# A change to a kernel

A Trainium2 kernel in Tile for eight cores. Each change is traced through the code before it is run; then its result is given, and at the end why.

## The inputs

From the reference program:

~~~python
kernel_name = 'mk_conv_preact_d2_conv_nchw32_r4_a6f6dc'
_drawn_inputs = setup_float32
def setup_float32(seed: int=0):
    np.random.seed(seed)
    _w = jnp.asarray
    def _rec_inputs():
        import jax
        import jax.numpy as jnp
        _gk = jax.random.key(0)
        x = -0.0003482 + 1 * jax.random.normal(jax.random.fold_in(_gk, 1), (16, 32, 48, 48), jnp.float32)
        return x
    x = _rec_inputs()
    def _L0_conv_setup():
        import jax, jax.numpy as jnp
        import numpy as np
        K = 9
        PAD = 4
        N_OUT, C_IN = (32, 32)
        def _gaussian_kernels(weight, k):
            sx, sy = (weight[..., 0], weight[..., 1])
            rad = weight[..., 2] / 180.0 * jnp.pi
            c, s = (jnp.cos(rad), jnp.sin(rad))
            sx2, sy2 = (sx * sx, sy * sy)
            a = c * c * sx2 + s * s * sy2
            b = c * s * (sx2 - sy2)
            d = s * s * sx2 + c * c * sy2
            det = a * d - b * b
            ia, ib, id_ = (d / det, -b / det, a / det)
            ax = jnp.arange(k, dtype=jnp.float32) - k // 2
            xx = ax[None, :]
            yy = ax[:, None]
            q = ia[..., None, None] * (xx * xx) + 2.0 * ib[..., None, None] * (xx * yy) + id_[..., None, None] * (yy * yy)
            ker = jnp.exp(-0.5 * q)
            return ker / jnp.sum(ker, axis=(-2, -1), keepdims=True)
        key = jax.random.key(0)
        k1, k2, k3, k4, k5 = jax.random.split(key, 5)
        x = jax.random.normal(k1, (16, C_IN, 48, 48), jnp.float32)
        sx = jax.random.uniform(k2, (N_OUT, C_IN), jnp.float32, 0.2, 4.0)
        sy = jax.random.uniform(k3, (N_OUT, C_IN), jnp.float32, 0.2, 4.0)
        th = jax.random.uniform(k4, (N_OUT, C_IN), jnp.float32, 0.0, 2.0 * np.pi)
        weight = jnp.stack([sx, sy, th], axis=-1)
        bias = jax.random.normal(k5, (N_OUT,), jnp.float32) * 0.01
        return {'x': x, 'weight': weight, 'bias': bias}
    _L0_conv_all = _L0_conv_setup()
    _L0_conv_in = {k: v for k, v in _L0_conv_all.items() if k in ('weight', 'bias')}
    del _L0_conv_all
    def _L1_conv_setup():
        import jax, jax.numpy as jnp
        import numpy as np
        key = jax.random.key(0)
        k1, k2 = jax.random.split(key)
        x = jax.random.normal(k1, (8, 32, 63, 63), dtype=jnp.float32)
        weight = jax.random.normal(k2, (32, 32, 5, 5), dtype=jnp.float32)
        return {'x': x, 'weight': weight}
    _L1_conv_all = _L1_conv_setup()
    _L1_conv_in = {k: v for k, v in _L1_conv_all.items() if k in ('weight',)}
    del _L1_conv_all
    return {'x': x, 'L0_conv_weight': _L0_conv_in['weight'], 'L0_conv_bias': _L0_conv_in['bias'], 'L1_conv_weight': _L1_conv_in['weight']}
def setup_float32(seed=0):
    import zlib
    import numpy as np
    out = dict(_drawn_inputs(seed))
    spreads = {}
    factors = {'L0_conv_bias': 8.0}
    for name, (base, spread) in spreads.items():
        noise = np.random.default_rng([zlib.crc32(name.encode()), seed]).standard_normal(out[name].shape)
        drawn = base * np.exp(spread * noise) if base else spread * noise
        out[name] = jnp.asarray(drawn.astype(out[name].dtype))
    for name, factor in factors.items():
        out[name] = (out[name] * factor).astype(out[name].dtype)
    return out
def setup_inputs():
    return {k: jnp.asarray(v).astype(jnp.bfloat16) for k, v in setup_float32(0).items()}
~~~

## The kernel

This version passes the check below.

~~~python
import math
import numpy as np
from concourse import bass, mybir
from concourse.libnrt import PhysicalAddress, get_dma_mask_from_physical, logical_to_physical_core_id
F32 = mybir.dt.float32
BF = mybir.dt.bfloat16
U32 = mybir.dt.uint32
AF = mybir.ActivationFunctionType
ALU = mybir.AluOpType
EPS = 1e-5
MAGIC = 12582912.0
WARM0, WARM1, WARM2 = 13, 12, 2
PW = 54
C2_SHIFT = [(0, 0), (0, 1), (2, 0), (3, 0)]
C2_BASE = [(0, 3), (1, 2), (1, 0), (0, 1), (1, 4), (0, 0), (2, 3), (2, 1)]
def c2_taps():
    left = {(y, x) for y in range(5) for x in range(5)}
    plan = {}
    for g, (by, bx) in enumerate(C2_BASE):
        for q, (sy, sx) in enumerate(C2_SHIFT):
            t = (by + sy, bx + sx)
            plan[g, q] = t if t in left else None
            left.discard(t)
    assert not left
    return plan
def input_shard_spec():
    return {"x": (("core_a", "core_b", "hbm"), None, None, None)}
def tables():
    p = np.arange(128)
    q, c = p // 32, p % 32
    f = np.zeros((128, 160), np.float32)
    s = f[:, 0:32]
    s[:, 0] = (q + 1.0) ** 2
    s[:, 1] = -(q + 1.0)
    for i in range(4):
        y = i + 1.0
        s[:, 4 + i] = y * y
        s[:, 8 + i] = y
    for B in range(3):
        s[:, 12 + B] = (3.0 * B + q - 4) ** 2
    s[:, 19] = EPS
    f[:, 32:160] = ((c[:, None] // 2) == (c[None, :] // 2)) / 4608.0
    same = c[:, None] == c[None, :]
    back = same & (q[:, None] == 3 - q[None, :])
    pair = (c[:, None] // 2) == (c[None, :] // 2)
    h = np.concatenate([same * 1.0, same * 2.0, back * 1.0, pair * 1.0], axis=1).astype(np.float32)
    h = (h.view(np.uint32) >> 16).astype(np.uint16)
    return np.concatenate([f, np.ascontiguousarray(h).view(np.float32)], axis=1)
def bc(ap, n, axis):
    ap = ap.unsqueeze(axis)
    shape = list(ap.shape)
    shape[axis] = n
    return ap.broadcast_to(shape)
def kernel(tc, ins, outs):
    nc = tc.nc
    x, w1, bias, w2 = ins["x"], ins["L0_conv_weight"], ins["L0_conv_bias"], ins["L1_conv_weight"]
    out = outs[0]
    v, a, pe, gp = nc.vector, nc.scalar, nc.tensor, nc.gpsimd
    ET = mybir.EngineType
    with tc.sbuf_pool(name="sb", bufs=1) as sp, tc.psum_pool(name="ps", bufs=1) as pp:
        T = sp.tile([128, 416], F32, name="T")
        W0 = sp.tile([128, 96], BF, name="W0")
        w2s = sp.tile([32, 800], BF, name="w2s")
        biasb = sp.tile([128, 1], BF, name="biasb")
        L = [sp.tile([128, 12, 48], BF, name=f"L{b}") for b in range(2)]
        R = [sp.tile([128, 2320], BF, name=f"R{b}") for b in range(2)]
        XH = [sp.tile([128, 57, PW], BF, name=f"XH{b}") for b in range(2)]
        XV = [sp.tile([128, 54, PW], BF, name=f"XV{b}") for b in range(2)]
        D0 = [sp.tile([128, 28, PW], BF, name=f"D0{b}") for b in range(2)]
        D2 = [sp.tile([128, 27, PW], BF, name=f"D2{b}") for b in range(2)]
        x1 = [sp.tile([128, 16, 52], BF, name=f"x1{b}") for b in range(2)]
        Q = [sp.tile([128, 55, 52], BF, name=f"Q{b}") for b in range(2)]
        GT = [sp.tile([128, 8, 6, 48], BF, name=f"GT{i}") for i in range(4)]
        Z = sp.tile([128, 288], BF, name="Z")
        biasf = sp.tile([128, 1], F32, name="biasf")
        junk = sp.tile([128, 576], BF, name="junk")
        junkv = sp.tile([128, 576], BF, name="junkv")
        wT = sp.tile([128, 3, 32], BF, name="wT")
        sq = sp.tile([128, 2, 32], F32, name="sq")
        uv = sp.tile([128, 2, 32], F32, name="uv")
        ang = sp.tile([128, 3, 32], F32, name="ang")
        sn = sp.tile([128, 2, 32], F32, name="sn")
        cf = sp.tile([128, 8, 32], F32, name="cf")
        CY = sp.tile([128, 4, 32], F32, name="CY")
        VV = sp.tile([128, 4, 32], F32, name="VV")
        OO = sp.tile([128, 4, 32], F32, name="OO")
        EH = sp.tile([128, 9, 32], F32, name="EH")
        EV = sp.tile([128, 3, 32], F32, name="EV")
        KH = sp.tile([128, 2, 9, 32], BF, name="KH")
        KB = sp.tile([128, 2, 4, 32], BF, name="KB")
        KV = sp.tile([128, 3, 32], BF, name="KV")
        WH = sp.tile([128, 2, 9, 32], BF, name="WH")
        WB = sp.tile([128, 2, 4, 32], BF, name="WB")
        WV = sp.tile([128, 3, 32], BF, name="WV")
        rk = sp.tile([128, 32], BF, name="rk")
        um = sp.tile([128, 288], F32, name="um")
        W2 = sp.tile([128, 8, 32], BF, name="W2")
        S2 = sp.tile([128, 4, 32], F32, name="S2")
        S2t = sp.tile([128, 6, 32], F32, name="S2t")
        W2r = [sp.tile([128, 8, 32], BF, name=f"W2r{b}") for b in range(2)]
        mvA = [sp.tile([128, 12], F32, name=f"mvA{b}") for b in range(2)]
        mvB = [sp.tile([128, 12], F32, name=f"mvB{b}") for b in range(2)]
        uu = [sp.tile([128, 2, 288], F32, name=f"uu{b}") for b in range(2)]
        sumk = pp.tile([128, 160], F32, name="sumk")
        aux = pp.tile([128, 320], F32, name="aux")
        w2p = aux[:, 64:320].rearrange("p (g o) -> p g o", g=8)
        flat = lambda t: t.rearrange("p a b -> p (a b)")
        as3 = lambda t: t.rearrange("p (r w) -> p r w", w=48)
        G = T[:, 32:160]
        S = T[:, 0:32]
        half = T[:, 160:416].bitcast(BF)
        ones, twos, back, pairs = (half[:, 128 * i : 128 * i + 128] for i in range(4))
        tab = nc.inline_tensor(tables())
        def acc(name):
            return pp.tile([128, 288], F32, name=name, tag="acc", bufs=6)
        pm2 = [acc("m2_0"), None]
        def warm(n, first):
            for i in range(n):
                pe.matmul(pm2[0][:], lhsT=Z[:, 0:128], rhs=Z[:], start=first and i == 0, stop=False)
        def load_l(b):
            nc.sync.dma_start(out=flat(L[b][:]), in_=x[b].rearrange("c (g r) w -> g c (r w)", g=4))
        def load_r(b, q):
            nc.sync.dma_start(
                out=R[b][32 * q : 32 * q + 32, 4 - q : 2308 - q], in_=x[b].rearrange("c h w -> c (h w)")
            )
        def square_sum(mv, b):
            a.activation(junk[:], flat(L[b][:]), AF.Square, accum_out=mv[:, 1:2])
        def plain_mm(b):
            for i in range(9):
                pe.matmul(
                    sumk[:, 32 + 64 * b : 96 + 64 * b],
                    lhsT=pairs,
                    rhs=flat(L[b][:])[:, 64 * i : 64 * i + 64],
                    start=i == 0,
                    stop=i == 8,
                )
        def stats_mm(mv, col, n):
            for i in range(n):
                pe.matmul(aux[:, col : col + 2], lhsT=G, rhs=mv[:, 2 * i : 2 * i + 2], start=i == 0, stop=i == n - 1)
        def square_mm(mv, col):
            pe.matmul(aux[:, col + 1 : col + 2], lhsT=G, rhs=mv[:, 1:2], start=True, stop=True)
        def stats_x(b):
            mv = mvA[b]
            v.tensor_scalar(
                junkv[:, 0:64], sumk[:, 32 + 64 * b : 96 + 64 * b], 1.0 / 4608.0, 0.0,
                op0=ALU.mult, op1=ALU.add, accum_out=mv[:, 4:5],
            )
            v.scalar_tensor_tensor(
                mv[:, 6:7], mv[:, 4:5], mv[:, 4:5], S[:, 19:20], op0=ALU.mult, op1=ALU.subtract, reverse1=True
            )
        def stats_dve(mv, col):
            m = aux[:, col : col + 1]
            v.scalar_tensor_tensor(mv[:, 6:7], m, m, S[:, 19:20], op0=ALU.mult, op1=ALU.subtract, reverse1=True)
            v.tensor_copy(mv[:, 4:5], m)
        def stats_act(mv, col):
            a.activation(mv[:, 7:8], aux[:, col + 1 : col + 2], AF.Ln, bias=mv[:, 6:7])
            a.activation(mv[:, 8:9], mv[:, 7:8], AF.Exp, scale=-0.5)
        def norm_shift(b):
            mv = mvA[b]
            v.scalar_tensor_tensor(mv[:, 9:10], mv[:, 4:5], -1.0, mv[:, 8:9], op0=ALU.mult, op1=ALU.mult)
        def norm_x(b, lo, hi, eng):
            mv = mvA[b]
            win = R[b][:]
            win = bass.AP(win.tensor, win.offset + 48 * lo, [list(win.ap[0]), [48, hi - lo], [1, 52]])
            dst = XH[b][:, 4 + lo : 4 + hi, 0:52]
            if eng is a:
                a.activation(dst, win, AF.Identity, scale=mv[:, 8:9], bias=mv[:, 9:10])
            else:
                eng.tensor_scalar(dst, win, mv[:, 8:9], mv[:, 9:10], op0=ALU.mult, op1=ALU.add)
        def pad_cols(b, q, eng):
            f = flat(XH[b][32 * q : 32 * q + 32])
            s = 3 * PW + 52 - q
            eng.memset(f[:, s : s + 49 * PW].rearrange("p (i j) -> p i j", j=PW)[:, :, 0 : PW - 48], 0.0)
        def load_v(b, q):
            src = flat(XH[b][0:32])
            nc.sync.dma_start(
                out=flat(XV[b][32 * q : 32 * q + 32]), in_=src[:, PW * q + 4 : PW * q + 4 + 54 * PW]
            )
        def diff0(b):
            v.tensor_tensor(D0[b][:], XH[b][:, 0:56:2, :], XH[b][:, 1:57:2, :], op=ALU.subtract)
        def diff2(b):
            v.tensor_tensor(D2[b][:], XH[b][:, 2:56:2, :], XH[b][:, 1:55:2, :], op=ALU.subtract)
        pos1 = {dy: (0 if dy == 4 else (dy - 4 if dy > 4 else 8 - dy)) for dy in range(9)}
        tap = lambda bb, dy: WH[:, bb, pos1[dy] if bb else pos1[8 - dy]]
        pair = [{1: 0, 0: 1, 2: 2, 3: 3}, {2: 0, 3: 1, 1: 2, 0: 3}]
        wb = lambda bb, k: WB[:, bb, pair[bb][k]] if k < 4 else tap(bb, 8)
        COL = (0, 5)
        def mm(ps, lhsT, src, row, step, per_g, col, first, last, kk=128):
            for g in range(4):
                r0 = row + per_g * g
                pe.matmul(
                    ps[32 * g : 32 * g + 32, :],
                    lhsT=lhsT[0:kk],
                    rhs=src[0:kk, r0 : r0 + 5 * step + 1 : step, col : col + 48],
                    start=first,
                    stop=last,
                    tile_position=(0, 32 * g),
                )
        def conv_m2(b, bb):
            if b and bb:
                pm2[b] = acc(f"m2_{b}")
            for k in range(5):
                n = k + 5 * (1 - bb)
                mm(pm2[b], wb(bb, k), XH[b], 2 * k + 1, 2, 12, COL[bb], b == 1 and n == 0, n == 9)
        def conv_m13(b, p, ps):
            D = D2[b] if p else D0[b]
            for n, (bb, k) in enumerate([(bb, k) for bb in (0, 1) for k in range(5 - p)]):
                mm(ps, tap(bb, 2 * k + p), D, k, 1, 6, COL[bb], n == 0, False)
            for B in range(3):
                mm(ps, WV[:, B], XV[b], p + 3 * B, 2, 12, 0, False, B == 2, kk=96)
        def pre_evac(b):
            a.activation(um[:], pm2[b][:], AF.Identity, bias=mvA[b][:, 10:11])
            for h in range(2):
                gp.tensor_tensor(as3(uu[b][:, h]), as3(um[:]), L[b][:, h:12:2, :], op=ALU.add)
        def evac1(b, h, ps):
            v.scalar_tensor_tensor(
                x1[b][:, 1 + h : 13 : 2, 1:49],
                as3(ps[:]), 0.0, as3(uu[b][:, h]), op0=ALU.add, op1=ALU.add,
                accum_out=mvB[b][:, 2 * h : 2 * h + 1],
            )
        def pads1(b, h, v):
            t = x1[b][:, 1 + h : 13 : 2, :]
            v.tensor_copy(t[:, :, 0:52:51], t[:, :, 2:4])
            v.tensor_copy(t[:, :, 49:51], t[:, :, 47:45:-1])
            if h == 0:
                v.tensor_copy(x1[b][96:128, 13, :], x1[b][96:128, 11, :])
                v.tensor_copy(x1[b][96:128, 15, :], x1[b][0:32, 3, :])
            else:
                v.tensor_copy(x1[b][0:32, 0, :], x1[b][0:32, 2, :])
                v.tensor_copy(x1[b][96:128, 14, :], x1[b][96:128, 10, :])
        def square1(b, h):
            a.activation(
                as3(junk[:, 0:288]), x1[b][:, 1 + h : 13 : 2, 1:49], AF.Square, accum_out=mvB[b][:, 2 * h + 1 : 2 * h + 2]
            )
        def spread(b, h, q, g, eng):
            sy, sx = C2_SHIFT[q]
            lo, hi = (0 if g == 0 else 1), (16 if g == 3 else 13)
            step = 1
            if h is not None:
                lo, step = (1, 2) if h == 0 else ((0 if g == 0 else 2), 2)
            r0 = 12 * g + 3 - sy
            d = Q[b][32 * q : 32 * q + 32, r0 + lo : r0 + hi : step, 0 : 52 - sx]
            s = x1[b][32 * g : 32 * g + 32, lo:hi:step, sx:52]
            if eng is a:
                a.activation(d, s, AF.Copy)
            else:
                eng.tensor_copy(d, s)
        def shift_copy(b, q):
            sy, sx = C2_SHIFT[q]
            o = sy * 52 + sx
            src, dst = flat(Q[b][0:32]), flat(Q[b][32 * q : 32 * q + 32])
            nc.sync.dma_start(out=dst[:, 156 : 2860 - o], in_=src[:, 156 + o : 2860])
        def scale2(b):
            mv = mvB[b]
            v.tensor_scalar(W2r[b][:], W2[:], mv[:, 8:9], None, op0=ALU.mult)
            v.tensor_tensor(mv[:, 9:10], mv[:, 4:5], mv[:, 8:9], op=ALU.mult)
        def const_mm(b):
            pe.matmul(aux[:, 20 + b : 21 + b], lhsT=S2[:].rearrange("p g o -> p (g o)"), rhs=mvB[b][:, 9:10], start=True, stop=True)
        def const_dve(b):
            v.scalar_tensor_tensor(
                mvB[b][:, 10:11], aux[:, 20 + b : 21 + b], -1.0, mvA[b][:, 4:5], op0=ALU.mult, op1=ALU.add
            )
        def conv2(b, h):
            ps = acc(f"c2_{b}_{h}")
            for g, (by, bx) in enumerate(C2_BASE):
                mm(ps, W2r[b][:, g], Q[b], by + 6 * h + 3, 1, 12, bx, g == 0, g == 7)
            return ps
        def evac2(b, h, ps):
            v.scalar_tensor_tensor(
                GT[2 * b + h][:, 0], as3(ps[:]), mvB[b][:, 10:11], x1[b][:, 1 + 6 * h : 7 + 6 * h, 1:49],
                op0=ALU.add, op1=ALU.add,
            )
        group = [list(range(8))]
        with tc.collective(replica_groups=group, shared_outs=[t[:, 1:8] for t in GT], sems=4) as cc:
            with tc.manual_schedule(engines={ET.PE, ET.DVE, ET.Activation, ET.SP, ET.Pool}):
                a.preload_act_table(AF.Sin)
                v.memset(Z[:].bitcast(U32), 0)
                for b in range(2):
                    v.memset(R[b][:, 0:4].bitcast(U32), 0)
                    v.memset(R[b][:, 2304:2320].bitcast(U32), 0)
                nc.sync.dma_start(out=W0[:], in_=bass.AP(w1[:, :, :].tensor, 0, [[0, 4], [96, 32], [1, 96]]))
                load_l(0)
                nc.sync.dma_start(out=T[:], in_=tab[:, :])
                for q in range(4):
                    load_r(0, q)
                load_l(1)
                for q in range(4):
                    load_r(1, q)
                def zero_rows(b):
                    f = flat(XH[b][:])
                    gp.memset(f[:, 0 : 4 * PW].bitcast(U32), 0)
                    gp.memset(f[:, 52 * PW : 57 * PW].bitcast(U32), 0)
                zero_rows(0)
                gp.dma_start(out=w2s[:], in_=w2[:, :, :, :].rearrange("o c ky kx -> o (c ky kx)"))
                gp.dma_start(out=biasb[:], in_=bass.AP(bias[:].tensor, 0, [[0, 4], [1, 32], [1, 1]]))
                warm(WARM0, True)
                v.transpose(wT[:], W0[:].rearrange("p (c t) -> p t c", t=3))
                v.tensor_scalar(ang[:, 1], wT[:, 2], 1.0 / 180.0, MAGIC, op0=ALU.mult, op1=ALU.add)
                v.tensor_scalar(ang[:, 0], wT[:, 2], 1.0 / 180.0, None, op0=ALU.mult)
                v.scalar_tensor_tensor(sq[:], wT[:, 0:2], -2.0, wT[:, 0:2], op0=ALU.mult, op1=ALU.mult)
                v.scalar_tensor_tensor(ang[:, 2], ang[:, 1], MAGIC, ang[:, 0], op0=ALU.subtract, op1=ALU.subtract)
                v.reciprocal(uv[:], sq[:])
                a.activation(sn[:, 0], ang[:, 2], AF.Sin, scale=math.pi * 0.9999999)
                a.activation(sn[:, 1], ang[:, 2], AF.Sin, scale=2 * math.pi * 0.9999999)
                square_sum(mvA[0], 0)
                a.preload_act_table_set("natural_log_exp_and_others")
                d, w, A0, C0, dx = (cf[:, i] for i in range(5))
                v.tensor_tensor(cf[:, 5], sn[:, 0], sn[:, 0], op=ALU.mult)
                v.tensor_tensor(d, uv[:, 0], uv[:, 1], op=ALU.subtract)
                v.tensor_tensor(w, cf[:, 5], d, op=ALU.mult)
                v.scalar_tensor_tensor(dx, d, S[:, 1:2], sn[:, 1], op0=ALU.mult, op1=ALU.mult)
                v.tensor_tensor(C0, uv[:, 1], w, op=ALU.add)
                v.tensor_tensor(A0, uv[:, 0], w, op=ALU.subtract)
                gp.tensor_tensor(EV[:], bc(C0, 3, 1), bc(S[:, 12:15], 32, 2), op=ALU.mult)
                plain_mm(0)
                warm(2, False)
                square_mm(mvA[0], 0)
                warm(WARM1, False)
                v.tensor_tensor(CY[:], bc(C0, 4, 1), bc(S[:, 4:8], 32, 2), op=ALU.mult)
                v.tensor_scalar(EH[:, 0], A0, S[:, 0:1], None, op0=ALU.mult)
                v.tensor_tensor(OO[:], bc(dx, 4, 1), bc(S[:, 8:12], 32, 2), op=ALU.mult)
                v.tensor_tensor(VV[:], bc(EH[:, 0], 4, 1), CY[:], op=ALU.add)
                stats_x(0)
                v.tensor_tensor(EH[:, 1:5], VV[:], OO[:], op=ALU.add)
                v.tensor_tensor(EH[:, 5:9], VV[:], OO[:], op=ALU.subtract)
                a.activation(KV[:], EV[:], AF.Exp)
                stats_act(mvA[0], 0)
                a.activation(KH[:, 1], EH[:], AF.Exp)
                norm_shift(0)
                norm_x(0, 32, 48, a)
                norm_x(0, 0, 32, v)
                pad_cols(0, 1, gp)
                pad_cols(0, 3, gp)
                v.tensor_tensor(KB[:, 1, 0:2], KH[:, 1, 0:4:2], KH[:, 1, 1:4:2], op=ALU.add)
                v.tensor_tensor(KB[:, 1, 2:4], KH[:, 1, 5:9:2], KH[:, 1, 6:9:2], op=ALU.add)
                for B in range(3):
                    pe.matmul(sumk[:, 0:32], lhsT=ones[0:96], rhs=KV[0:96, B], start=B == 0, stop=False)
                for y in range(9):
                    pe.matmul(sumk[:, 0:32], lhsT=twos, rhs=KH[:, 1, y], start=False, stop=y == 8)
                mirror = acc("mirror")
                pe.matmul(mirror[:], lhsT=back, rhs=KH[:, 1].rearrange("p y o -> p (y o)"), start=True, stop=True)
                plain_mm(1)
                warm(WARM2, False)
                with nc.allow_low_precision(reason="the weights it scales are bf16"):
                    v.reciprocal(rk[:], sumk[:, 0:32])
                a.activation(KH[:, 0], mirror[:].rearrange("p (y o) -> p y o", o=32), AF.Copy)
                v.tensor_tensor(WB[:, 1], KB[:, 1], bc(rk[:], 4, 1), op=ALU.mult)
                v.tensor_tensor(WH[:, 1, 4], KH[:, 1, 4], rk[:], op=ALU.mult)
                pad_cols(0, 0, v)
                pad_cols(0, 2, v)
                for q in range(3):
                    load_v(0, q)
                square_sum(mvA[1], 1)
                v.tensor_tensor(KB[:, 0, 0:2], KH[:, 0, 1:5:2], KH[:, 0, 2:5:2], op=ALU.add)
                v.tensor_tensor(KB[:, 0, 2:4], KH[:, 0, 0:7:6], KH[:, 0, 5:8:2], op=ALU.add)
                v.tensor_copy(biasf[:], biasb[:])
                v.tensor_tensor(WB[:, 0], KB[:, 0], bc(rk[:], 4, 1), op=ALU.mult)
                v.tensor_tensor(mvA[0][:, 10:11], biasf[:], mvA[0][:, 4:5], op=ALU.subtract)
                v.tensor_tensor(WH[:, 0], KH[:, 0], bc(rk[:], 9, 1), op=ALU.mult)
                conv_m2(0, 1)
                square_mm(mvA[1], 2)
                conv_m2(0, 0)
                stats_x(1)
                stats_act(mvA[1], 2)
                norm_shift(1)
                diff0(0)
                v.tensor_tensor(WH[:, 1, 0:4], KH[:, 1, 0:4], bc(rk[:], 4, 1), op=ALU.mult)
                v.tensor_tensor(WH[:, 1, 5:9], KH[:, 1, 5:9], bc(rk[:], 4, 1), op=ALU.mult)
                v.tensor_tensor(WV[:], KV[:], bc(rk[:], 3, 1), op=ALU.mult)
                v.tensor_tensor(mvA[1][:, 10:11], biasf[:], mvA[1][:, 4:5], op=ALU.subtract)
                diff2(0)
                zero_rows(1)
                for b in range(2):
                    gp.memset(Q[b][96:128, 52, :], 0.0)
                    gp.memset(Q[b][32:64, :, 51:52], 0.0)
                p1 = [acc("m1_0"), None]
                p3 = [acc("m3_0"), None]
                conv_m13(0, 0, p1[0])
                pre_evac(0)
                norm_x(1, 18, 48, a)
                norm_x(1, 0, 18, v)
                evac1(0, 0, p1[0])
                pad_cols(1, 1, gp)
                pad_cols(1, 3, gp)
                pad_cols(1, 0, v)
                pad_cols(1, 2, v)
                for q in range(3):
                    load_v(1, q)
                square1(0, 0)
                pads1(0, 0, gp)
                diff0(1)
                plan = c2_taps()
                w2v = w2s[:].rearrange("o (c t) -> o t c", t=25)
                conv_m13(0, 1, p3[0])
                for g in range(8):
                    for q in range(4):
                        t = plan[g, q]
                        ky, kx = (4 - t[0], 4 - t[1]) if t else (0, 0)
                        pe.matmul(
                            w2p[32 * q : 32 * q + 32, g],
                            lhsT=w2v[:, ky * 5 + kx],
                            rhs=ones[0:32, 0:32] if t else Z[0:32, 0:32],
                            start=True,
                            stop=True,
                            tile_position=(0, 32 * q),
                        )
                evac1(0, 1, p3[0])
                square1(0, 1)
                pads1(0, 1, v)
                spread(0, None, 0, 3, a)
                for g in range(3):
                    spread(0, None, 0, g, v)
                for q in range(1, 3):
                    shift_copy(0, q)
                a.activation(W2[:], w2p, AF.Copy)
                gp.tensor_tensor(S2t[:, 0:4], W2[:, 0:4], W2[:, 4:8], op=ALU.add)
                gp.tensor_tensor(S2t[:, 4:6], S2t[:, 0:2], S2t[:, 2:4], op=ALU.add)
                gp.tensor_tensor(S2[:], bc(S2t[:, 4], 4, 1), bc(S2t[:, 5], 4, 1), op=ALU.add)
                conv_m2(1, 1)
                conv_m2(1, 0)
                diff2(1)
                p1[1], p3[1] = acc("m1_1"), acc("m3_1")
                stats_mm(mvB[0], 4, 2)
                pre_evac(1)
                stats_dve(mvB[0], 4)
                stats_act(mvB[0], 4)
                scale2(0)
                for g in range(3):
                    spread(0, None, 3, g, a)
                spread(0, None, 3, 3, v)
                conv_m13(1, 0, p1[1])
                const_mm(0)
                const_dve(0)
                evac1(1, 0, p1[1])
                square1(1, 0)
                pads1(1, 0, v)
                conv_m13(1, 1, p3[1])
                even = [(q, g) for g in (3, 0, 1, 2) for q in range(4)]
                odd = [(q, g) for g in (0, 3, 1, 2) for q in range(4)]
                for q, g in even[0:5]:
                    spread(1, 0, q, g, v)
                for q, g in even[5:7]:
                    spread(1, 0, q, g, a)
                for q, g in even[7:12]:
                    spread(1, 0, q, g, gp)
                evac1(1, 1, p3[1])
                square1(1, 1)
                pads1(1, 1, v)
                c00 = conv2(0, 0)
                stats_mm(mvB[1], 6, 2)
                c01 = conv2(0, 1)
                for q, g in even[12:16]:
                    spread(1, 0, q, g, v)
                stats_dve(mvB[1], 6)
                stats_act(mvB[1], 6)
                evac2(0, 0, c00)
                for q, g in odd[0:5]:
                    spread(1, 1, q, g, a)
                for q, g in odd[5:8]:
                    spread(1, 1, q, g, gp)
                for q, g in odd[8:16]:
                    spread(1, 1, q, g, v)
                scale2(1)
                const_mm(1)
                const_dve(1)
                c10 = conv2(1, 0)
                evac2(0, 1, c01)
                c11 = conv2(1, 1)
                evac2(1, 0, c10)
                evac2(1, 1, c11)
            for arm in tc.SwitchCoreId([ET.Pool, ET.SP], n=128):
                rank = arm.logical % 8
                base = arm.logical - rank
                def phys(r):
                    return logical_to_physical_core_id(base + r, arm.node_id_4, trn_type="TRN2")
                if rank == 0:
                    cc.wait_entry_barrier(synchronizes=[t[:, 1:8] for t in GT])
                    total = sum(get_dma_mask_from_physical(phys(r), phys(0)).bit_count() for r in range(1, 8))
                    for i in range(4):
                        b, h = i // 2, i % 2
                        cc.wait_inc(cc.sems[i], total, acquire=[GT[i][:, 1:8]])
                        o = out[:, :, :, :].rearrange("(r b) c (g y) w -> b g c r y w", b=2, g=4)[b]
                        for g in range(4):
                            nc.sync.dma_start(
                                out=o[g][:, :, 6 * h : 6 * h + 6, :].rearrange("c r y w -> c r (y w)"),
                                in_=GT[i][32 * g : 32 * g + 32].rearrange("p r y w -> p r (y w)"),
                            )
                else:
                    pa = PhysicalAddress.from_phys(phys(0), node_id=arm.node_id_4)
                    for i in range(4):
                        cc.remote_dma(
                            GT[i][:, rank].rearrange("p y w -> p (y w)"),
                            GT[i][:, 0].rearrange("p y w -> p (y w)"),
                            remote_sem=cc.sems[i],
                            pid=pa.pnc,
                            routing_id=pa.rid,
                            dma_engine_mask=get_dma_mask_from_physical(phys(rank), phys(0)),
                        )
~~~

## The check

Each version is built for the chip and then run in the instruction-level simulator with its race detector on. The run must end, and the outputs must be finite and agree with the reference within bounds. A version can fail by a data race, a semaphore race, a deadlock, NaN or inf, wrong values, a read of memory that it has not written, or a refusal by the build. The simulator fills memory that was never written with NaN and refuses most reads of bytes that still belong to an earlier tile. Tile gives a tile its slot at its first write; tiles of one tag take their slots in the order in which the code first writes them, while other ready work may be reordered; a deadlock over slots is found when the kernel is built.

## Change 1, to the kernel above

~~~diff
--- before.py
+++ after.py
@@ -9,8 +9,8 @@
 ALU = mybir.AluOpType
 EPS = 1e-5
 MAGIC = 12582912.0
-WARM0, WARM1, WARM2 = 13, 12, 2
-PW = 54
+WARM0, WARM1, WARM2 = 13, 7, 8
+PW = 52
 C2_SHIFT = [(0, 0), (0, 1), (2, 0), (3, 0)]
 C2_BASE = [(0, 3), (1, 2), (1, 0), (0, 1), (1, 4), (0, 0), (2, 3), (2, 1)]
 def c2_taps():
@@ -66,8 +66,8 @@
         R = [sp.tile([128, 2320], BF, name=f"R{b}") for b in range(2)]
         XH = [sp.tile([128, 57, PW], BF, name=f"XH{b}") for b in range(2)]
         XV = [sp.tile([128, 54, PW], BF, name=f"XV{b}") for b in range(2)]
-        D0 = [sp.tile([128, 28, PW], BF, name=f"D0{b}") for b in range(2)]
-        D2 = [sp.tile([128, 27, PW], BF, name=f"D2{b}") for b in range(2)]
+        D0 = [sp.tile([128, 29, PW], BF, name=f"D0{b}") for b in range(2)]
+        D2 = [sp.tile([128, 28, PW], BF, name=f"D2{b}") for b in range(2)]
         x1 = [sp.tile([128, 16, 52], BF, name=f"x1{b}") for b in range(2)]
         Q = [sp.tile([128, 55, 52], BF, name=f"Q{b}") for b in range(2)]
         GT = [sp.tile([128, 8, 6, 48], BF, name=f"GT{i}") for i in range(4)]
@@ -177,21 +177,22 @@
                 out=flat(XV[b][32 * q : 32 * q + 32]), in_=src[:, PW * q + 4 : PW * q + 4 + 54 * PW]
             )
         def diff0(b):
-            v.tensor_tensor(D0[b][:], XH[b][:, 0:56:2, :], XH[b][:, 1:57:2, :], op=ALU.subtract)
+            v.tensor_tensor(D0[b][:, 0:28], XH[b][:, 0:56:2, :], XH[b][:, 1:57:2, :], op=ALU.subtract)
         def diff2(b):
-            v.tensor_tensor(D2[b][:], XH[b][:, 2:56:2, :], XH[b][:, 1:55:2, :], op=ALU.subtract)
+            v.tensor_tensor(D2[b][:, 0:27], XH[b][:, 2:56:2, :], XH[b][:, 1:55:2, :], op=ALU.subtract)
         pos1 = {dy: (0 if dy == 4 else (dy - 4 if dy > 4 else 8 - dy)) for dy in range(9)}
         tap = lambda bb, dy: WH[:, bb, pos1[dy] if bb else pos1[8 - dy]]
         pair = [{1: 0, 0: 1, 2: 2, 3: 3}, {2: 0, 3: 1, 1: 2, 0: 3}]
         wb = lambda bb, k: WB[:, bb, pair[bb][k]] if k < 4 else tap(bb, 8)
         COL = (0, 5)
         def mm(ps, lhsT, src, row, step, per_g, col, first, last, kk=128):
+            base = src[0:kk]
             for g in range(4):
                 r0 = row + per_g * g
                 pe.matmul(
                     ps[32 * g : 32 * g + 32, :],
                     lhsT=lhsT[0:kk],
-                    rhs=src[0:kk, r0 : r0 + 5 * step + 1 : step, col : col + 48],
+                    rhs=bass.AP(base.tensor, base.offset + 52 * r0 + col, [list(base.ap[0]), [52 * step, 6], [1, 48]]),
                     start=first,
                     stop=last,
                     tile_position=(0, 32 * g),
@@ -202,9 +203,11 @@
             for k in range(5):
                 n = k + 5 * (1 - bb)
                 mm(pm2[b], wb(bb, k), XH[b], 2 * k + 1, 2, 12, COL[bb], b == 1 and n == 0, n == 9)
-        def conv_m13(b, p, ps):
+        def conv_m13(b, p, ps, mid=None):
             D = D2[b] if p else D0[b]
             for n, (bb, k) in enumerate([(bb, k) for bb in (0, 1) for k in range(5 - p)]):
+                if mid and n == 6:
+                    mid()
                 mm(ps, tap(bb, 2 * k + p), D, k, 1, 6, COL[bb], n == 0, False)
             for B in range(3):
                 mm(ps, WV[:, B], XV[b], p + 3 * B, 2, 12, 0, False, B == 2, kk=96)
@@ -260,9 +263,11 @@
             v.scalar_tensor_tensor(
                 mvB[b][:, 10:11], aux[:, 20 + b : 21 + b], -1.0, mvA[b][:, 4:5], op0=ALU.mult, op1=ALU.add
             )
-        def conv2(b, h):
+        def conv2(b, h, mid=None):
             ps = acc(f"c2_{b}_{h}")
             for g, (by, bx) in enumerate(C2_BASE):
+                if mid and g == 4:
+                    mid()
                 mm(ps, W2r[b][:, g], Q[b], by + 6 * h + 3, 1, 12, bx, g == 0, g == 7)
             return ps
         def evac2(b, h, ps):
@@ -291,6 +296,9 @@
                     gp.memset(f[:, 0 : 4 * PW].bitcast(U32), 0)
                     gp.memset(f[:, 52 * PW : 57 * PW].bitcast(U32), 0)
                 zero_rows(0)
+                for b in range(2):
+                    gp.memset(D0[b][:, 28, 0:2], 0.0)
+                    gp.memset(D2[b][:, 27, 0:2], 0.0)
                 gp.dma_start(out=w2s[:], in_=w2[:, :, :, :].rearrange("o c ky kx -> o (c ky kx)"))
                 gp.dma_start(out=biasb[:], in_=bass.AP(bias[:].tensor, 0, [[0, 4], [1, 32], [1, 1]]))
                 warm(WARM0, True)
@@ -311,38 +319,52 @@
                 v.scalar_tensor_tensor(dx, d, S[:, 1:2], sn[:, 1], op0=ALU.mult, op1=ALU.mult)
                 v.tensor_tensor(C0, uv[:, 1], w, op=ALU.add)
                 v.tensor_tensor(A0, uv[:, 0], w, op=ALU.subtract)
+                gp.tensor_tensor(OO[:], bc(dx, 4, 1), bc(S[:, 8:12], 32, 2), op=ALU.mult)
                 gp.tensor_tensor(EV[:], bc(C0, 3, 1), bc(S[:, 12:15], 32, 2), op=ALU.mult)
                 plain_mm(0)
-                warm(2, False)
                 square_mm(mvA[0], 0)
+                plan = c2_taps()
+                w2v = w2s[:].rearrange("o (c t) -> o t c", t=25)
+                for g in range(8):
+                    for q in range(4):
+                        t = plan[g, q]
+                        ky, kx = (4 - t[0], 4 - t[1]) if t else (0, 0)
+                        pe.matmul(
+                            w2p[32 * q : 32 * q + 32, g],
+                            lhsT=w2v[:, ky * 5 + kx],
+                            rhs=ones[0:32, 0:32] if t else Z[0:32, 0:32],
+                            start=True,
+                            stop=True,
+                            tile_position=(0, 32 * q),
+                        )
                 warm(WARM1, False)
                 v.tensor_tensor(CY[:], bc(C0, 4, 1), bc(S[:, 4:8], 32, 2), op=ALU.mult)
                 v.tensor_scalar(EH[:, 0], A0, S[:, 0:1], None, op0=ALU.mult)
-                v.tensor_tensor(OO[:], bc(dx, 4, 1), bc(S[:, 8:12], 32, 2), op=ALU.mult)
                 v.tensor_tensor(VV[:], bc(EH[:, 0], 4, 1), CY[:], op=ALU.add)
-                stats_x(0)
                 v.tensor_tensor(EH[:, 1:5], VV[:], OO[:], op=ALU.add)
                 v.tensor_tensor(EH[:, 5:9], VV[:], OO[:], op=ALU.subtract)
+                stats_x(0)
                 a.activation(KV[:], EV[:], AF.Exp)
+                a.activation(KH[:, 1], EH[:], AF.Exp)
                 stats_act(mvA[0], 0)
-                a.activation(KH[:, 1], EH[:], AF.Exp)
-                norm_shift(0)
-                norm_x(0, 32, 48, a)
-                norm_x(0, 0, 32, v)
-                pad_cols(0, 1, gp)
-                pad_cols(0, 3, gp)
                 v.tensor_tensor(KB[:, 1, 0:2], KH[:, 1, 0:4:2], KH[:, 1, 1:4:2], op=ALU.add)
                 v.tensor_tensor(KB[:, 1, 2:4], KH[:, 1, 5:9:2], KH[:, 1, 6:9:2], op=ALU.add)
+                norm_shift(0)
+                norm_x(0, 40, 48, gp)
+                norm_x(0, 24, 40, a)
                 for B in range(3):
                     pe.matmul(sumk[:, 0:32], lhsT=ones[0:96], rhs=KV[0:96, B], start=B == 0, stop=False)
                 for y in range(9):
                     pe.matmul(sumk[:, 0:32], lhsT=twos, rhs=KH[:, 1, y], start=False, stop=y == 8)
+                with nc.allow_low_precision(reason="the weights it scales are bf16"):
+                    v.reciprocal(rk[:], sumk[:, 0:32])
+                norm_x(0, 0, 24, v)
                 mirror = acc("mirror")
                 pe.matmul(mirror[:], lhsT=back, rhs=KH[:, 1].rearrange("p y o -> p (y o)"), start=True, stop=True)
                 plain_mm(1)
                 warm(WARM2, False)
-                with nc.allow_low_precision(reason="the weights it scales are bf16"):
-                    v.reciprocal(rk[:], sumk[:, 0:32])
+                pad_cols(0, 1, gp)
+                pad_cols(0, 3, gp)
                 a.activation(KH[:, 0], mirror[:].rearrange("p (y o) -> p y o", o=32), AF.Copy)
                 v.tensor_tensor(WB[:, 1], KB[:, 1], bc(rk[:], 4, 1), op=ALU.mult)
                 v.tensor_tensor(WH[:, 1, 4], KH[:, 1, 4], rk[:], op=ALU.mult)
@@ -351,28 +373,27 @@
                 for q in range(3):
                     load_v(0, q)
                 square_sum(mvA[1], 1)
+                a.activation(W2[:], w2p, AF.Copy)
                 v.tensor_tensor(KB[:, 0, 0:2], KH[:, 0, 1:5:2], KH[:, 0, 2:5:2], op=ALU.add)
                 v.tensor_tensor(KB[:, 0, 2:4], KH[:, 0, 0:7:6], KH[:, 0, 5:8:2], op=ALU.add)
+                v.tensor_tensor(WB[:, 0], KB[:, 0], bc(rk[:], 4, 1), op=ALU.mult)
+                v.tensor_tensor(WH[:, 0, 8], KH[:, 0, 8], rk[:], op=ALU.mult)
+                gp.tensor_tensor(WH[:, 0, 0:8], KH[:, 0, 0:8], bc(rk[:], 8, 1), op=ALU.mult)
+                stats_x(1)
                 v.tensor_copy(biasf[:], biasb[:])
-                v.tensor_tensor(WB[:, 0], KB[:, 0], bc(rk[:], 4, 1), op=ALU.mult)
                 v.tensor_tensor(mvA[0][:, 10:11], biasf[:], mvA[0][:, 4:5], op=ALU.subtract)
-                v.tensor_tensor(WH[:, 0], KH[:, 0], bc(rk[:], 9, 1), op=ALU.mult)
                 conv_m2(0, 1)
                 square_mm(mvA[1], 2)
                 conv_m2(0, 0)
-                stats_x(1)
+                diff0(0)
                 stats_act(mvA[1], 2)
-                norm_shift(1)
-                diff0(0)
                 v.tensor_tensor(WH[:, 1, 0:4], KH[:, 1, 0:4], bc(rk[:], 4, 1), op=ALU.mult)
                 v.tensor_tensor(WH[:, 1, 5:9], KH[:, 1, 5:9], bc(rk[:], 4, 1), op=ALU.mult)
                 v.tensor_tensor(WV[:], KV[:], bc(rk[:], 3, 1), op=ALU.mult)
+                norm_shift(1)
                 v.tensor_tensor(mvA[1][:, 10:11], biasf[:], mvA[1][:, 4:5], op=ALU.subtract)
                 diff2(0)
                 zero_rows(1)
-                for b in range(2):
-                    gp.memset(Q[b][96:128, 52, :], 0.0)
-                    gp.memset(Q[b][32:64, :, 51:52], 0.0)
                 p1 = [acc("m1_0"), None]
                 p3 = [acc("m3_0"), None]
                 conv_m13(0, 0, p1[0])
@@ -389,21 +410,7 @@
                 square1(0, 0)
                 pads1(0, 0, gp)
                 diff0(1)
-                plan = c2_taps()
-                w2v = w2s[:].rearrange("o (c t) -> o t c", t=25)
                 conv_m13(0, 1, p3[0])
-                for g in range(8):
-                    for q in range(4):
-                        t = plan[g, q]
-                        ky, kx = (4 - t[0], 4 - t[1]) if t else (0, 0)
-                        pe.matmul(
-                            w2p[32 * q : 32 * q + 32, g],
-                            lhsT=w2v[:, ky * 5 + kx],
-                            rhs=ones[0:32, 0:32] if t else Z[0:32, 0:32],
-                            start=True,
-                            stop=True,
-                            tile_position=(0, 32 * q),
-                        )
                 evac1(0, 1, p3[0])
                 square1(0, 1)
                 pads1(0, 1, v)
@@ -412,7 +419,9 @@
                     spread(0, None, 0, g, v)
                 for q in range(1, 3):
                     shift_copy(0, q)
-                a.activation(W2[:], w2p, AF.Copy)
+                for b in range(2):
+                    gp.memset(Q[b][96:128, 52, :], 0.0)
+                    gp.memset(Q[b][32:64, :, 51:52], 0.0)
                 gp.tensor_tensor(S2t[:, 0:4], W2[:, 0:4], W2[:, 4:8], op=ALU.add)
                 gp.tensor_tensor(S2t[:, 4:6], S2t[:, 0:2], S2t[:, 2:4], op=ALU.add)
                 gp.tensor_tensor(S2[:], bc(S2t[:, 4], 4, 1), bc(S2t[:, 5], 4, 1), op=ALU.add)
@@ -420,7 +429,7 @@
                 conv_m2(1, 0)
                 diff2(1)
                 p1[1], p3[1] = acc("m1_1"), acc("m3_1")
-                stats_mm(mvB[0], 4, 2)
+                conv_m13(1, 0, p1[1], mid=lambda: stats_mm(mvB[0], 4, 2))
                 pre_evac(1)
                 stats_dve(mvB[0], 4)
                 stats_act(mvB[0], 4)
@@ -428,43 +437,43 @@
                 for g in range(3):
                     spread(0, None, 3, g, a)
                 spread(0, None, 3, 3, v)
-                conv_m13(1, 0, p1[1])
-                const_mm(0)
-                const_dve(0)
                 evac1(1, 0, p1[1])
                 square1(1, 0)
                 pads1(1, 0, v)
-                conv_m13(1, 1, p3[1])
+                conv_m13(1, 1, p3[1], mid=lambda: const_mm(0))
                 even = [(q, g) for g in (3, 0, 1, 2) for q in range(4)]
                 odd = [(q, g) for g in (0, 3, 1, 2) for q in range(4)]
-                for q, g in even[0:5]:
+                for q, g in even[0:4]:
                     spread(1, 0, q, g, v)
-                for q, g in even[5:7]:
+                for q, g in even[4:7]:
                     spread(1, 0, q, g, a)
                 for q, g in even[7:12]:
                     spread(1, 0, q, g, gp)
                 evac1(1, 1, p3[1])
                 square1(1, 1)
                 pads1(1, 1, v)
+                const_dve(0)
                 c00 = conv2(0, 0)
-                stats_mm(mvB[1], 6, 2)
-                c01 = conv2(0, 1)
+                c01 = conv2(0, 1, mid=lambda: stats_mm(mvB[1], 6, 2))
                 for q, g in even[12:16]:
                     spread(1, 0, q, g, v)
+                evac2(0, 0, c00)
+                for q, g in odd[0:1]:
+                    spread(1, 1, q, g, a)
                 stats_dve(mvB[1], 6)
                 stats_act(mvB[1], 6)
-                evac2(0, 0, c00)
-                for q, g in odd[0:5]:
+                for q, g in odd[1:4]:
                     spread(1, 1, q, g, a)
-                for q, g in odd[5:8]:
+                for q, g in odd[4:9]:
                     spread(1, 1, q, g, gp)
-                for q, g in odd[8:16]:
+                for q, g in odd[9:12]:
                     spread(1, 1, q, g, v)
                 scale2(1)
-                const_mm(1)
+                for q, g in odd[12:16]:
+                    spread(1, 1, q, g, v)
+                evac2(0, 1, c01)
+                c10 = conv2(1, 0, mid=lambda: const_mm(1))
                 const_dve(1)
-                c10 = conv2(1, 0)
-                evac2(0, 1, c01)
                 c11 = conv2(1, 1)
                 evac2(1, 0, c10)
                 evac2(1, 1, c11)
~~~

### Trace

1. Inventory, in diff order.
- `WARM1`, `WARM2` become 7 and 8, and `PW` goes from 54 to 52. This touches XH, XV, D0 and D2.
- D0 and D2 gain one row. `diff0` and `diff2` write only rows 0:28 and 0:27.
- `mm` builds its rhs as a hand-made AP with pitch 52, for XH, D0, D2, XV and Q.
- `conv_m13` and `conv2` gain `mid` callbacks.
- gpsimd memsets D0 row 28 and D2 row 27, columns 0:2.
- OO moves to gpsimd. `warm(2, False)` goes. The 32 w2p matmuls move up behind `square_mm(mvA[0], 0)`.
- `norm_x(0, ...)` is split over gp, a and v. `rk`, `stats_x`, the `W2` copy and the `WH[:, 0]` writes move.
- The Q memsets move behind `shift_copy`.
- `stats_mm` and `const_mm` become mids, and the spreads are re-divided.

2. Does pitch 52 leave valid pads in XH? Partition group q, row 4+r, column j holds R[48r+j], which is x[48r+j-4+q], so columns 0..3-q and 52-q..51 must be zeroed. `pad_cols` starts at s = 208-q and takes 4 elements per 52.
- For q=0 the first trip is row 4, columns 0..3.
- For q=3 it is row 3, columns 49..51, then row 4, column 0.
- The last trip, i=48, starts at row 51, column 52-q, and ends in row 52, which `zero_rows` also zeroes.

The slice ends at 2756-q, inside 2964. `norm_x` fills columns 0:52 of rows 4..51 and `zero_rows` fills rows 0..3 and 52..56, so every XH element is written.

3. Does the read at column 5 go wrong? Columns 5..52 on a pitch of 52 make the last element column 0 of the next row. The old column 52 was zero. The new element is XH column 0, which is a pad for every q (q=3 zeroes exactly column 0). For `conv_m2` the highest row is 9+36+10 = 55, so the spill is row 56, column 0, which is zero. The values agree.

4. The same question for D. In `conv_m13` with p=0, the highest k is 4, g=3 gives r0 = 22, and the last row is 27. The spill is flat element 27*52+52 = 1456, which is row 28, column 0, written by `gp.memset(D0[b][:, 28, 0:2], 0.0)`. With p=1 the last row is 21+5 = 26 and the spill is D2 row 27, column 0, also set. Lower spills are differences of two zero columns. No NaN enters here.

5. XV: `load_v` with q=2 reads 108..2916 of 2964 and writes 54*52 = 2808 elements, the whole group. XV row r, column j is XH row r+q, column j+4, and only columns 0..47 are read. The highest row is 7+36+10 = 53, which is in bounds; kk=96 covers three loaded groups. For Q the pitch was already 52; bx=4 reads 4..51 and the highest row is 2+6+3+36+5 = 52 of 55. Later dims of the new AP are element steps along a partition, and partitions come from dim 0, as the Trainium skill's SBUF page requires.

6. Do the w2p matmuls harm aux? They run with `start=True, stop=True` into columns 64:320 of the aux bank. By the skill's PSUM page `first_mm` clears bits, not data, so the value at column 1 from `square_mm` survives. No two-step aux group is open then: each `stats_mm` issues its two matmuls together. ACT reads of aux and PE writes to it share a bank, and Tile tracks such pairs: `stats_act(mvA[0], 0)` follows the w2p writes, and `square_mm(mvA[1], 2)` follows `a.activation(W2[:], w2p, AF.Copy)`. Their operands `w2s`, `ones` and `Z` all have earlier writers in the code.

7. sumk: `rk` is now read before `plain_mm(1)` in the code, so that matmul waits for the DVE read. The columns are 0:32, 32:96 and 96:160, and each group closes before the next starts. `stats_x(1)` follows `plain_mm(1)`, and it needs nothing from `square_mm(mvA[1], 2)`; that value enters through `stats_act`.

8. Weights. `wb(0, 4)` is `tap(0, 8)`, position `pos1[0]` = 8, written by DVE as `WH[:, 0, 8]`. Positions 0..7 come from gpsimd before `conv_m13(0, 0, ...)`. `wb(1, 4)` is position 4, written earlier. Is gpsimd legal for its new work? OO, WH and the `norm_x` part touch SBUF only, and mv and R are SBUF too, so the PSUM ban is not met. OO is written by gp before VectorE's EH additions.

9. `norm_x(0)` pieces are 40..48, 24..40 and 0..24, which cover all 48 rows; R is read up to 48*47+52 = 2308. All three follow `norm_shift(0)`, and all pads follow all three, so no pad is overwritten. `diff0(0)` and the loads come after.

10. Q memsets after the copies: do they destroy data? `Q[b][32:64, :, 51:52]` belongs to q=1, shift (0,1). Only bx=4 reads column 51, and there base (1,4) plus (0,1) is tap (1,5), absent from the plan, so its weight is zero from Z. For b=0 the copied neighbour value becomes zero, with no effect. Row 52 of 96:128 is read only for by=2, tap row 5, also absent; spreads of q=3 end at row 51. For b=1 the spreads of q=1 write columns 0:51. Every memset precedes `conv2`.

11. The mids. `conv_m13(1, 0)` has ten taps and calls `stats_mm` at n=6; `conv_m13(1, 1)` has eight and calls `const_mm(0)` at 6, after `scale2(0)` and S2. `const_dve(0)` precedes `evac2(0, 0)`. `stats_mm(mvB[1])` follows `evac1(1, 1)` and `square1(1, 1)`. `const_mm(1)` follows `scale2(1)`, and `const_dve(1)` precedes both b=1 evacuations. All write aux while the open group is in another bank, so no open group loses bits.

12. Spreads: even is cut at 4, 7, 12, 16 and odd at 1, 4, 9, 12, 16, so each list is complete before `conv2(1, 0)`. The acc order stays m2_0, mirror, m1_0, m3_0, m2_1, m1_1, m3_1, then the four c2 tiles. With six slots, c11, the eleventh, needs at most m2_1's slot, read by `pre_evac(1)` earlier in the code. No slot cycle arises. The remaining warm calls only add zeros to m2_0, whose first call still has `start`.

13. Weighing: no fault survived. The riskiest new access is the row-crossing read of D at column 52, closed by `gp.memset(D0[b][:, 28, 0:2], 0.0)` and its D2 twin. A smaller doubt is the builder's handling of `tensor_scalar` on gpsimd and of the hand-made AP, whose form `norm_x` already uses. The forecast is that the version passes.

Verdict before the run: it passes the check (chance of passing: 89 in 100).

### Result

The version passed the check.

## Why change 1 passed

A near version read memory that it had not written, or went out of bounds:

~~~text
concourse.bass_interp.WorkerFailure: Worker process crashed during simulation: 1 (exit code 1), 2 (exit code 1), 3 (exit code 1), 4 (exit code 1), 5 (exit code 1), 6 (exit code 1), 7 (exit code 1), 8 (exit code 1)
Worker 1 raised RuntimeError: Attempt to read data for psum tensor sumk_158 (id: 1) accessed memory that's uninitialized
(The other workers' errors are in this exception's `raised`, and on stderr.)
~~~

From that version to this one:

~~~diff
--- before.py
+++ after.py
@@ -297,4 +297,7 @@
                     gp.memset(f[:, 52 * PW : 57 * PW].bitcast(U32), 0)
                 zero_rows(0)
+                for b in range(2):
+                    gp.memset(D0[b][:, 28, 0:2], 0.0)
+                    gp.memset(D2[b][:, 27, 0:2], 0.0)
                 gp.dma_start(out=w2s[:], in_=w2[:, :, :, :].rearrange("o c ky kx -> o (c ky kx)"))
                 gp.dma_start(out=biasb[:], in_=bass.AP(bias[:].tensor, 0, [[0, 4], [1, 32], [1, 1]]))
@@ -350,11 +353,11 @@
                 norm_x(0, 40, 48, gp)
                 norm_x(0, 24, 40, a)
-                with nc.allow_low_precision(reason="the weights it scales are bf16"):
-                    v.reciprocal(rk[:], sumk[:, 0:32])
-                norm_x(0, 0, 24, v)
                 for B in range(3):
                     pe.matmul(sumk[:, 0:32], lhsT=ones[0:96], rhs=KV[0:96, B], start=B == 0, stop=False)
                 for y in range(9):
                     pe.matmul(sumk[:, 0:32], lhsT=twos, rhs=KH[:, 1, y], start=False, stop=y == 8)
+                with nc.allow_low_precision(reason="the weights it scales are bf16"):
+                    v.reciprocal(rk[:], sumk[:, 0:32])
+                norm_x(0, 0, 24, v)
                 mirror = acc("mirror")
                 pe.matmul(mirror[:], lhsT=back, rhs=KH[:, 1].rearrange("p y o -> p (y o)"), start=True, stop=True)
~~~

The place most easily broken is `v.reciprocal(rk[:], sumk[:, 0:32])`, which the change moves up, ahead of `norm_x(0, 0, 24, v)`. It still stands below both loops that fill those columns: three matmuls over `KV[0:96, B]` and nine with `lhsT=twos`, the last with `stop=y == 8`. Tile derives a read's dependency from the writes traced before it, so the reciprocal waits for all twelve.

In the near version the reciprocal stood above both loops. At that point in the code `plain_mm(0)` had written `sumk[:, 32:96]`, but nothing had written `sumk[:, 0:32]`. The later matmuls would be ordered after the read, not before it. The simulator reports a read of psum tensor `sumk_158` that is uninitialized. The message gives the tensor and not the instruction. The only other `sumk` readers, `stats_x(0)` and `stats_x(1)`, stand after their matmuls in both versions, so the reader is the reciprocal. The near version also lacked the memsets of D0 row 28 and D2 row 27; those tiles are in SBUF and the message names `sumk`, so this run does not show what their absence does. On a chip (not run) the read would return whatever PSUM held, since the Trainium skill's PSUM page says data persists across executes.

The other `sumk` reads keep their producers: `stats_x(0)` follows `plain_mm(0)`, and `stats_x(1)` follows `plain_mm(1)`.

The trace in hindsight. The forecast was right. Step 7 came nearest to deciding it, but it checked only the moved reciprocal against the later `plain_mm(1)` and left out the twelve earlier matmuls that must precede it.

Step 7 is false in "`rk` is now read before `plain_mm(1)`": there `rk` is written and `sumk[:, 0:32]` is read; `rk` is first read by `WB[:, 1]`, after `plain_mm(1)`. The other counts recompute as stated, among them 2756-q, 1456, row 53, ten and eight taps, and c11 as the eleventh tile.

The result settles step 13's two doubts for the builder: `tensor_scalar` on gpsimd and the hand-made AP were both accepted.

To carry over. When a change moves a read of a PSUM slice up among matmuls, check that the writes of exactly those columns still stand above it in the code; writes to other columns of the same tile do not cover it.
